# A change to a kernel

A Trainium2 kernel in raw Bass. Each change is traced through the code before it is run; then its result is given, and at the end why.

## The inputs

From the reference program:

~~~python
kernel_name = 'mk_decoder_preln_d2_seqx_r8_e20e03'
~~~

The reference program's inputs, by name, type and shape:

~~~text
x: float32 [64, 128, 128]
ctx_1024: float32 [64, 120, 128]
fside_BxS2_0: float32 [64, 120]
L0_attn_Wq: float32 [128, 128]
L0_attn_Wk: float32 [128, 128]
L0_attn_Wv: float32 [128, 128]
L0_attn_Wp: float32 [128, 128]
L0_attn_bp: float32 [128]
L0_xattn_Wq: float32 [128, 128]
L0_xattn_bq: float32 [128]
L0_xattn_Wk: float32 [128, 128]
L0_xattn_bk: float32 [128]
L0_xattn_Wv: float32 [128, 128]
L0_xattn_bv: float32 [128]
L0_xattn_Wo: float32 [128, 128]
L0_xattn_bo: float32 [128]
L0_ffn_Wm: float32 [128, 128]
L0_ffn_bm: float32 [128]
L0_ffn_expert_emb: float32 [16, 16]
L0_ffn_W1: float32 [16, 16, 64]
L0_ffn_b1: float32 [16, 64]
L0_ffn_W2: float32 [16, 64, 16]
L0_ffn_b2: float32 [16, 16]
L0_ffn_Wo: float32 [128, 128]
L0_ffn_bo: float32 [128]
L1_attn_wq: float32 [128, 128]
L1_attn_bq: float32 [128]
L1_attn_wk: float32 [128, 128]
L1_attn_bk: float32 [128]
L1_attn_wv: float32 [128, 128]
L1_attn_bv: float32 [128]
L1_attn_wo: float32 [128, 128]
L1_attn_bo: float32 [128]
L1_attn_rot_cos: float32 [512, 4]
L1_attn_rot_sin: float32 [512, 4]
L1_xattn_in_proj_weight: float32 [384, 128]
L1_xattn_in_proj_bias: float32 [384]
L1_xattn_out_proj_weight: float32 [128, 128]
L1_xattn_out_proj_bias: float32 [128]
L1_ffn_norm_scale: float32 [128]
L1_ffn_w_router: float32 [8, 128]
L1_ffn_w_up: float32 [8, 512, 128]
L1_ffn_w_down: float32 [8, 128, 256]
~~~

## The kernel

This version passes the check below. Parts that the changes do not touch are left out, as marked.

~~~python
import math
from contextlib import ExitStack
import concourse.bass as bass
from concourse import mybir
F32, F32R = mybir.dt.float32, mybir.dt.float32r
ACT = mybir.ActivationFunctionType
ALU = mybir.AluOpType
AX = mybir.AxisListType
BATCH, SEQ, EMB, CTX = 64, 128, 128, 120
HEADS, HD = 16, 8
G = 2
class Step:
    def __init__(self, i, off):
        self.i, self.off, self.static, self.ring = i, off, isinstance(i, int), off % 2
    def back(self, n):
        return Step(self.i, self.off - n)
    def count(self, per_step, plus):
        return self.i * (2 * per_step) + (self.off * per_step + plus)
    def half(self, per_use, uses=0):
        return self.i * per_use + (self.off // 2 + uses) * per_use
# ... lines 21 to 24 left out
def need(eng, sem, value):
    if not isinstance(value, int) or value > 0:
        eng.wait_ge(sem, value)
# ... lines 28 to 41 left out
def attention_phase(nc, kind, tag, x_sb, const, stacks, dram):
    cross = kind in ("cross", "weighted")
    linear, scrambled, weighted = kind == "linear", kind == "scrambled", kind == "weighted"
    keys = CTX if cross else SEQ
    kn, qn = G * keys, G * SEQ
    scale = 1.0 if linear else 1.0 / math.sqrt(EMB if kind == "cross" else HD)
    q_blocks, k_stack, q_hi, k_blocks = stacks["q_blocks"], stacks["k_stack"], stacks["q_hi"], stacks["k_blocks"]
    steps_n = BATCH // G
    uses = [("xnT", 0), ("q", 0), ("k", 0), ("v", 0)]
    if cross:
        uses = [("maxT", 2), ("ctxT", 0)] + uses
    if scrambled:
        uses = [("maxT", 2)] + uses + [("vback", 1)]
    uses += [("y1", 3), ("y0", 2)]
    pos = {name: n for n, (name, _) in enumerate(uses)}
    n_max, n_sp, n_pool, n_shift = (4, 8, 4, 4) if scrambled else (5, 8, 7, 1)
    ctx = ExitStack()
    with ctx:
        def sb(name, shape, dt=F32):
            return ctx.enter_context(nc.sbuf_tensor(f"{tag}_{name}", shape, dt))
# ... lines 62 to 64 left out
        wq, wk, wv = sb("wq", [128, EMB]), sb("wk", [128, EMB]), sb("wv", [128, EMB])
        wo, bo = sb("wo", [128, 4, EMB]), sb("bo", [128, EMB])
        bq, bk, bv = sb("bq", [128, 1]), sb("bk", [128, 1]), sb("bv", [128, EMB])
        stats, mv = sb("stats", [128, 2, G, 6]), sb("mv", [128, 2, G, 2])
        logvar, rstd = sb("logvar", [128, 2, G]), sb("rstd", [128, 2, G])
        xn, lnT = sb("xn", [128, 2, G, EMB]), sb("lnT", [128, 2, qn])
        q_parts, k_parts = sb("q_parts", [128, 2, 2, qn], F32R), sb("k_parts", [128, 2, 2, kn], F32R)
        v_raw, v_sb = sb("v_raw", [128, 2, G, EMB]), sb("v", [128, 2, G, EMB])
        if cross:
            ctx_in, ctxT = sb("ctx_in", [128, 2, G, EMB]), sb("ctxT", [128, 2, kn])
        if linear:
            feat = sb("feat", [128, 2, 2, 3, qn])
        else:
            negmax, negmaxT = sb("negmax", [128, 2, 16 * G]), sb("negmaxT", [16 if scrambled else 16 * G, 2, 16 * G * HD if scrambled else SEQ], F32R)
        if scrambled:
            vT, v_stack = sb("vT", [128, 2, qn]), sb("v_stack", [32, 4 * qn])
            k_placed, q_placed, v_placed = sb("k_placed", [128, 2, 4 * qn], F32R), sb("q_placed", [32, 2, 4 * qn], F32R), sb("v_placed", [32, 2, 4 * qn])
            rot, raw, raw_b = sb("rot", [128, 2, 4]), sb("raw", [128, 2, EMB]), sb("raw_b", [1, 2, EMB])
            rope_tmp, rot_b = sb("rope_tmp", [128, 2, 4, 16]), sb("rot_b", [1, 2, EMB])
# ... lines 84 to 90 stand in the diff
        passed = {eng.engine: sem(f"passed_{name}") for name, eng in (("dve", nc.vector), ("pool", nc.gpsimd), ("pe", nc.tensor), ("sp", nc.sync))}
        weights_in, stats_done, mv_done = sem("weights_in"), sem("stats_done"), sem("mv_done")
        logvar_done, rstd_done, xn_done, x_biased = sem("logvar_done"), sem("rstd_done"), sem("xn_done"), sem("x_biased")
        xnT_mm, q_mm, k_mm, v_mm = sem("xnT_mm"), sem("q_mm"), sem("k_mm"), sem("v_mm")
        lnT_ready, vraw_ready, v_ready = sem("lnT_ready"), sem("vraw_ready"), sem("v_ready")
        qhi_ready, qlo_ready, khi_ready, klo_ready = sem("qhi_ready"), sem("qlo_ready"), sem("khi_ready"), sem("klo_ready")
        stack_sp, stack_pool = sem2("stack_sp"), sem2("stack_pool")
        scoresT_mm, probs_ready, values_mm = sem("scoresT_mm"), sem("probs_ready"), sem("values_mm")
        logden_ready, recip_ready, attended_ready = sem("logden_ready"), sem("recip_ready"), sem("attended_ready")
        y_mm, y_added = sem("y_mm"), sem("y_added")
        if cross:
            ctx_loaded, ctxT_mm, ctxT_ready = sem2("ctx_loaded"), sem("ctxT_mm"), sem("ctxT_ready")
        if linear:
            feat_act, feat_done = sem("feat_act"), sem("feat_done")
        else:
            max_in, shift_in = sem2("max_in"), sem2("shift_in")
            scores_mm, max_done, maxT_mm, maxT_ready = sem("scores_mm"), sem("max_done"), sem("maxT_mm"), sem("maxT_ready")
        if scrambled:
            max_spread_done, queries_made = sem("max_spread_done"), sem("queries_made")
            vT_ready, vback_mm, v_in = sem("vT_ready"), sem("vback_mm"), sem2("v_in")
            k_in, k_in_pool, q_in = sem2("k_in"), sem2("k_in_pool"), sem2("q_in")
            q_grouped, k_grouped, v_grouped = sem("q_grouped"), sem("k_grouped"), sem("v_grouped")
            rope_in, rope_mul, rope_add, rope_done = sem("rope_in"), sem("rope_mul"), sem("rope_add"), sem("rope_done")
        def head(tile, g, b, n):
            return tile[:, (g * G + b) * n:(g * G + b + 1) * n]
        def heads4(tile, g, b, n):
            if scrambled:
                at = 16 * g + 8 * b
                return tile.rearrange("p j (f q) -> p j f q", f=16)[:, :, :, at:at + 8]
            return tile[:, :, (g * G + b) * n:(g * G + b + 1) * n]
        def rows_of(parts, r, part, j):
            return raw_words(parts[:, r, part, 64 * j:64 * j + 64] if scrambled else parts[32 * j:32 * j + 32, r, part, :])
        def grouped(tile):
# ... lines 124 to 129 stand in the diff
            lead = 5
            loops = (steps_n - lead) // 2
            for t in range(lead):
                body(Step(0, t))
            if before_loop:
                before_loop()
            with eng.Fori(0, loops) as i:
                for u in range(2):
                    body(Step(i, lead + u))
            for t in range(lead + 2 * loops, steps_n + 3):
                body(Step(0, t))
        n_weights = 8 if not linear else 5
        def pass_waits(eng):
            eng.sem_inc(passed[eng.engine], 1)
        with nc.Block() as block:
            @block.sync
            def _(sp):
                sp.dma_start(raw[:, 0, :] if scrambled else wq[:], dram["wq"]).then_inc(weights_in, 16)
                sp.dma_start(raw[:, 1, :] if scrambled else wk[:], dram["wk"]).then_inc(weights_in, 16)
                sp.dma_start(wv[:], dram["wv"]).then_inc(weights_in, 16)
# ... lines 150 to 233 left out
                            pool.tensor_tensor(den_w[:keys, r], const["ones"][:keys, 0:32].unsqueeze(1).broadcast_to([keys, G, 32]),
                                               a.broadcast_to([keys, G, 32]), ALU.mult).then_inc(v_ready, 1)
# ... lines 236 to 239 left out
            def _(act):
# ... lines 241 to 244 left out
                def rstd_of(s):
                    act.wait_ge(mv_done, s.count(1, 1))
                    act.activation(logvar[:, s.ring, :], mv[:, s.ring, :, 1], ACT.Ln, bias=const["eps_ln"][:]).then_inc(logvar_done, 1)
                    act.wait_ge(logvar_done, s.count(1, 1))
                    need(act, xn_done, s.count(1, -1))
                    act.activation(rstd[:, s.ring, :], logvar[:, s.ring, :], ACT.Exp, scale=-0.5).then_inc(rstd_done, 1)
                def recip_of(s, b):
                    act.wait_ge(values_mm, s.count(8, 4 * b + 4))
                    need(act, recip_ready, s.count(2, b - 1))
                    act.activation(logden[:, b, :], den_ps[:], ACT.Ln, bias=const["eps_den" if linear else "zero"][:]).then_inc(logden_ready, 1)
# ... lines 255 to 260 stand in the diff
                    r = t.ring
                    if not linear and live(C):
                        act.wait_ge(maxT_mm, C.count(1, 1))
                        need(act, shift_in[C.ring], C.half(16 * n_shift))
                        act.activation(negmaxT[:, C.ring, :], misc[0][0:negmaxT.shape[0], 0:negmaxT.shape[2]], ACT.Copy).then_inc(maxT_ready, 1)
                        act.wait_ge(maxT_ready, C.count(1, 1))
                        need(act, scoresT_mm, C.back(1).count(8, 0))
                        if scrambled:
                            for j in range(4):
                                act.dma_start(raw_words(q_blocks[C.ring][96:97, j, :]), raw_words(negmaxT[:, C.ring, 32 * G * j:32 * G * (j + 1)])) \
# ... lines 271 to 281 stand in the diff
                            need(act, v_mm, t.count(1, -1))
                            act.activation(ctxT[:, r, :], misc[pos["ctxT"] % 2][:, 0:kn], ACT.Copy).then_inc(ctxT_ready, 1)
                        bank = misc[pos["xnT"] % 2]
                        act.wait_ge(xnT_mm, t.count(1, 1))
                        need(act, v_mm, t.count(1, -1))
                        if scrambled:
                            for b in range(G):
                                act.activation(lnT[:, r, :].rearrange("p (j g b r) -> p b g j r", j=4, g=4, b=G)[:, b],
# ... lines 290 to 329 stand in the diff
                dve.wait_ge(weights_in, 16 * n_weights)
                if scrambled:
                    ident = const["ident"][:]
                    dve.tensor_reduce(out=query_f[:], in_=ident.rearrange("p (f r) -> p f r", r=8), axis=AX.X, op=ALU.max).then_inc(queries_made, 1)
                    dve.tensor_reduce(out=query_r[:], in_=ident.rearrange("p (f r) -> p r f", r=8), axis=AX.X, op=ALU.max).then_inc(queries_made, 1)
                    dve.wait_ge(rope_in, 32)
# ... lines 336 to 354 left out
                def stats_of(s):
                    for b in range(G):
                        dve.bn_stats(stats[:, s.ring, b, :], row_block(s, b)).then_inc(stats_done, 1)
                    dve.wait_ge(stats_done, s.count(G, G))
                    pass_waits(dve)
                    for b in range(G):
                        last = dve.bn_aggr(mv[:, s.ring, b, :], stats[:, s.ring, b, :])
                    last.then_inc(mv_done, 1)
                def normalise(s):
                    dve.wait_ge(rstd_done, s.count(1, 1))
                    dve.wait_ge(mv_done, s.count(1, 1))
                    need(dve, xnT_mm, s.count(1, -1))
                    for b in range(G):
                        last = dve.tensor_scalar(xn[:, s.ring, b, :], row_block(s, b), mv[:, s.ring, b, 0:1], rstd[:, s.ring, b:b + 1],
                                                 ALU.subtract, ALU.mult)
                    last.then_inc(xn_done, 1)
                def add_y(s, b):
                    dve.wait_ge(y_mm, s.count(2, b + 1))
                    dve.wait_ge(x_biased, s.count(1, 1))
                    dve.tensor_tensor(row_block(s, b), misc[1 - b][:, 0:EMB], row_block(s, b), ALU.add).then_inc(y_added, 1)
                def attend(s, b):
                    dve.wait_ge(recip_ready, s.count(2, b + 1))
                    need(dve, y_mm, s.count(2, b - 1))
                    def view(tile, order):
                        return tile.rearrange(f"p (j {order}) -> p j f r", j=4, f=16) if scrambled else tile
# ... lines 380 to 458 stand in the diff
                pe.wait_ge(weights_in, 16 * n_weights)
                if scrambled:
                    pe.wait_ge(rope_done, 1)
                rows = 96 if linear else 97
                def used(name, s):
                    if name in ("q", "k") and linear:
                        return feat_act, s.count(2, 1 + (name == "k"))
# ... lines 466 to 473 left out
                def take_bank(name, s):
                    at = pos[name]
                    while True:
# ... lines 477 to 482 left out
                        before, lag = uses[at]
                        if live(s.back(lag)):
                            pe.wait_ge(*used(before, s.back(lag)))
                            return
                def project_out(s, b, t):
                    pe.wait_ge(attended_ready, s.count(2, b + 1))
                    take_bank(f"y{b}", t)
# ... lines 490 to 579 stand in the diff
                    take_bank(uses[1][0], Step(0, 5))
                run_steps(pe, step, before_loop)
GF = 4
TOK = GF * SEQ
class ExpertPhase:
    def __init__(self, nc, ctx, tag):
        self.nc, self.ctx, self.tag, self.steps_n = nc, ctx, tag, BATCH // GF
        self.sem = Semaphores(nc, ctx, tag)
    def sb(self, name, shape, dt=F32):
        return self.ctx.enter_context(self.nc.sbuf_tensor(f"{self.tag}_{name}", shape, dt))
    def live(self, s):
        return not s.static or 0 <= s.off < self.steps_n
    def run_steps(self, eng, body):
# ... lines 593 to 600 left out
def experts_phase(nc, x_sb, const, ins):
    NH, NE, D, I = 8, 16, 16, 64
    with ExitStack() as ctx:
        ph = ExpertPhase(nc, ctx, "f0")
        sb, sem, live = ph.sb, ph.sem, ph.live
# ... lines 606 to 616 left out
        xn, lnT = sb("xn", [128, GF, EMB]), sb("lnT", [128, TOK])
# ... lines 618 to 628 left out
        banks = [ctx.enter_context(nc.psum_tensor(f"f0_bank{n}", [128, 512], F32)) for n in range(7)]
        hid_ps, exp_ps, spread_ps, comb_ps, misc = banks[0:2], banks[2:4], banks[4], banks[5], banks[6]
        stack_free = sem("stack_free")
        stats_seen, loaded, zeroed, w1_split, prepared = sem("stats_seen"), sem("loaded"), sem("zeroed"), sem("w1_split"), sem("prepared")
        stats_done, mv_done, logvar_done, rstd_done, xn_done, x_biased = (sem(n) for n in (
            "stats_done", "mv_done", "logvar_done", "rstd_done", "xn_done", "x_biased"))
        xnT_mm, lnT_ready, h_mm, hT_ready, hhi_ready, hlo_ready = (sem(n) for n in (
            "xnT_mm", "lnT_ready", "h_mm", "hT_ready", "hhi_ready", "hlo_ready"))
# ... lines 637 to 653 left out
        with nc.Block() as block:
# ... lines 655 to 697 left out
            def _(act):
                act.wait_ge(prepared, 1)
                def rstd_of(s):
                    act.wait_ge(mv_done, s.count(1, 1))
                    act.activation(logvar[:, s.ring, :], mv[:, s.ring, :, 1], ACT.Ln, bias=const["eps_ln"][:]).then_inc(logvar_done, 1)
                    act.wait_ge(logvar_done, s.count(1, 1))
                    act.activation(rstd[:, s.ring, :], logvar[:, s.ring, :], ACT.Exp, scale=-0.5).then_inc(rstd_done, 1)
                act.preload_act_table_set("natural_log_exp_and_others")
                rstd_of(Step(0, 0))
                def step(t):
                    M = t.back(1)
# ... lines 709 to 737 left out
            def _(dve):
                dve.wait_ge(prepared, 1)
                dve.tensor_copy(spread[:].rearrange("p a (e o) -> p (a e) o", o=16), const["ident"][:].unsqueeze(2).broadcast_to([128, 128, 16]))
# ... lines 741 to 754 left out
                def normalise(s):
                    dve.wait_ge(rstd_done, s.count(1, 1))
                    dve.wait_ge(mv_done, s.count(1, 1))
                    need(dve, xnT_mm, s.count(1, 0))
                    for b in range(GF):
                        last = dve.tensor_scalar(xn[:, b, :], row_block(s, b), mv[:, s.ring, b, 0:1], rstd[:, s.ring, b:b + 1], ALU.subtract, ALU.mult)
                    last.then_inc(xn_done, 1)
# ... lines 762 to 773 left out
                def step(t):
                    M, O = t.back(1), t.back(2)
# ... lines 776 to 907 left out
        sb, sem, live = ph.sb, ph.sem, ph.live
# ... lines 909 to 914 left out
        xn, xr = sb("xn", [128, GF, EMB]), sb("xr", [128, GF, EMB])
# ... lines 916 to 922 left out
        gate_ps, u_ps, y_ps, misc = banks[0:2], banks[2:4], banks[4:6], banks[6]
        stats_seen, loaded, prepared, w_split, rest_seq = sem("stats_seen"), sem("loaded"), sem("prepared"), sem("w_split"), sem("rest_seq")
        stats_done, mv_done, logvar_done, rstd_done, xn_done, xr_done, skip_added = (sem(n) for n in (
            "stats_done", "mv_done", "logvar_done", "rstd_done", "xn_done", "xr_done", "skip_added"))
# ... lines 927 to 954 left out
                def rstd_of(s):
                    act.wait_ge(mv_done, s.count(1, 1))
                    act.activation(logvar[:, s.ring, 0, :], mv[:, s.ring, :, 1], ACT.Ln, bias=const["eps_ln"][:])
                    act.activation(logvar[:, s.ring, 1, :], mv[:, s.ring, :, 1], ACT.Ln, bias=eps_both[:], scale=1.0 + 1e-6).then_inc(logvar_done, 1)
                    act.wait_ge(logvar_done, s.count(1, 1))
                    act.activation(rstd[:, s.ring, :, :], logvar[:, s.ring, :, :], ACT.Exp, scale=-0.5).then_inc(rstd_done, 1)
# ... lines 961 to 1153 left out
    def sb(name, shape, dt=F32):
        return ctx.enter_context(nc.sbuf_tensor(name, shape, dt))
    x_sb = sb("x_sb", [128, BATCH, EMB])
    const = {name: sb(f"const_{name}", shape) for name, shape in (
        ("ident", [128, 128]), ("ones", [128, 128]), ("causal", [128, 128]), ("eps_ln", [128, 1]), ("eps_den", [128, 1]),
        ("eps_rms", [128, 1]), ("zero", [128, 1]), ("abundance", [128, BATCH]))}
# ... lines 1160 to 1183 left out
    def sb(name, shape):
        return ctx.enter_context(nc.sbuf_tensor(f"{tag}_{name}", shape, F32R))
    stacks = {
        "q_blocks": [sb(f"q_blocks{r}", [128, 4, 4 * G * SEQ]) for r in range(2)],
        "k_blocks": [sb(f"k_blocks{r}", [128, 4, 4 * G * SEQ]) for r in range(2)],
        "k_stack": [sb(f"k_stack{r}", [128, 4 * G * SEQ]) for r in range(2)],
        "q_hi": [sb(f"q_hi{r}", [128, 4 * G * SEQ]) for r in range(2)],
# ... lines 1191 to 1209 left out
        x_sb, const = setup_constants(nc, ctx, ins)
# ... lines 1211 to 1249 left out
    for tag, (wq, wk, wv, wo, bq, bk, bv, bo) in {
        "c0": [a[f"L0_xattn_{n}"] for n in ("Wq", "Wk", "Wv", "Wo", "bq", "bk", "bv", "bo")],
        "c1": [w[:128], w[128:256], w[256:], wo, b[:128], b[128:256], b[256:], bo],
    }.items():
# ... lines 1254 to 1274 left out
~~~

## The check

Each version is built for the chip and then run in the instruction-level simulator with its race detector on. The run must end, and the outputs must be finite and agree with the reference within bounds. A version can fail by a data race, a semaphore race, a deadlock, NaN or inf, wrong values, a read of memory that it has not written, or a refusal by the build. The simulator fills memory that was never written with NaN and refuses most reads of bytes that still belong to an earlier tile.

## Change 1, to the kernel above

~~~diff
--- before.py
+++ after.py
@@ -84,7 +84,7 @@
             query_f, query_r, max_spread = sb("query_f", [128, 16], F32R), sb("query_r", [128, 8]), sb("max_spread", [128, 16 * G, 8], F32R)
         if weighted:
             den_w = sb("den_w", [128, 2, G, 32])
-        probs = sb("probs", [128, 4, 512])
+        probs = sb("probs", [128, 8, 512])
         logden, recip, attended = sb("logden", [128, 2, 512]), sb("recip", [128, 2, 512]), sb("attended", [128, 2, 512])
         banks = [ctx.enter_context(nc.psum_tensor(f"{tag}_bank{n}", [128, 512], F32)) for n in range(8)]
         misc, score_ps, scoreT_ps, out_ps, den_ps = banks[0:2], banks[2:4], banks[4:6], banks[6], banks[7]
@@ -124,6 +124,7 @@
             return tile.rearrange("p (q f r) -> p q f r", f=16, r=8)
         def placed(tile):
             return tile.rearrange("p (f q r) -> p q f r", f=16, r=8)
+        SLOTS = 10
         def live(s):
             return not s.static or 0 <= s.off < steps_n
         def run_steps(eng, body, before_loop=None):
@@ -255,6 +256,35 @@
                     act.wait_ge(logden_ready, s.count(2, b + 1))
                     need(act, attended_ready, s.count(2, b - 1))
                     act.activation(recip[:, b, :], logden[:, b, :], ACT.Exp, scale=-1.0).then_inc(recip_ready, 1)
+                def high_parts(t):
+                    r = t.ring
+                    for w, (mm, hi, parts, bias, n) in enumerate(((q_mm, qhi_ready, q_parts, bq, qn), (k_mm, khi_ready, k_parts, bk, kn))):
+                        src = misc[(pos["q"] + w) % 2][:, 0:n]
+                        act.wait_ge(mm, t.count(1, 1))
+                        if linear:
+                            need(act, feat_done, t.back(2).count(2, w + 1))
+                            act.activation(feat[:, r, w, 0, :], src, ACT.Exp)
+                            act.activation(feat[:, r, w, 1, :], src, ACT.Relu).then_inc(feat_act, 1)
+                            act.wait_ge(feat_done, t.count(2, w + 1))
+                            src = feat[:, r, w, 2, :]
+                        need(act, stack_sp[r], t.half(16 * n_sp))
+                        need(act, stack_pool[r], t.half(16 * n_pool))
+                        if not linear:
+                            need(act, max_in[r], t.half(16 * n_max))
+                        if scrambled:
+                            need(act, q_in[r], t.half(16 * 4))
+                            need(act, k_in[r], t.half(16 * 4))
+                            need(act, k_in_pool[r], t.half(16 * 8))
+                        act.activation(parts[:, r, 0, :], src, ACT.Identity, bias=const["zero"][:] if linear else bias[:]).then_inc(hi, 1)
+                def place_values(t):
+                    act.wait_ge(vT_ready, t.count(1, 1))
+                    need(act, v_grouped, t.count(1, -1))
+                    for j in range(4):
+                        act.dma_start(v_placed[8 * j:8 * j + 8, t.ring, :], vT[:, t.ring, 64 * j:64 * j + 64]).then_inc(v_in[t.ring], 16)
+                def group_q(t):
+                    act.wait_ge(q_in[t.ring], t.half(16 * 4, 1))
+                    need(act, scores_mm, t.back(1).count(8, 0))
+                    act.activation(grouped(q_hi[t.ring][0:32, :]), placed(q_placed[:, t.ring, :]), ACT.Copy).then_inc(q_grouped, 1)
                 rstd_of(Step(0, 0))
                 def step(t):
                     C = t.back(2)
@@ -271,11 +301,6 @@
                                     .then_inc(shift_in[C.ring], 16)
                         else:
                             act.dma_start(raw_words(q_blocks[C.ring][96:97, :, :]), raw_words(negmaxT[:, C.ring, :])).then_inc(shift_in[C.ring], 16)
-                    if scrambled and live(t.back(1)):
-                        B = t.back(1)
-                        act.wait_ge(q_in[B.ring], B.half(16 * 4, 1))
-                        need(act, scores_mm, B.back(1).count(8, 0))
-                        act.activation(grouped(q_hi[B.ring][0:32, :]), placed(q_placed[:, B.ring, :]), ACT.Copy).then_inc(q_grouped, 1)
                     if live(t):
                         if cross:
                             act.wait_ge(ctxT_mm, t.count(1, 1))
@@ -290,40 +315,24 @@
                                                bank[:, b * SEQ:(b + 1) * SEQ].rearrange("p (g j r) -> p g j r", g=4, j=4), ACT.Copy).then_inc(lnT_ready, 1)
                         else:
                             act.activation(lnT[:, r, :], bank[:, 0:qn], ACT.Copy).then_inc(lnT_ready, G)
-                        for w, (mm, hi, parts, bias, n) in enumerate(((q_mm, qhi_ready, q_parts, bq, qn), (k_mm, khi_ready, k_parts, bk, kn))):
-                            src = misc[(pos["q"] + w) % 2][:, 0:n]
-                            act.wait_ge(mm, t.count(1, 1))
-                            if linear:
-                                need(act, feat_done, t.back(2).count(2, w + 1))
-                                act.activation(feat[:, r, w, 0, :], src, ACT.Exp)
-                                act.activation(feat[:, r, w, 1, :], src, ACT.Relu).then_inc(feat_act, 1)
-                                act.wait_ge(feat_done, t.count(2, w + 1))
-                                src = feat[:, r, w, 2, :]
-                            need(act, stack_sp[r], t.half(16 * n_sp))
-                            need(act, stack_pool[r], t.half(16 * n_pool))
-                            if not linear:
-                                need(act, max_in[r], t.half(16 * n_max))
-                            if scrambled:
-                                need(act, q_in[r], t.half(16 * 4))
-                                need(act, k_in[r], t.half(16 * 4))
-                                need(act, k_in_pool[r], t.half(16 * 8))
-                            act.activation(parts[:, r, 0, :], src, ACT.Identity, bias=const["zero"][:] if linear else bias[:]).then_inc(hi, 1)
-                        if scrambled:
-                            act.wait_ge(vT_ready, t.count(1, 1))
-                            need(act, v_grouped, t.count(1, -1))
-                            for j in range(4):
-                                act.dma_start(v_placed[8 * j:8 * j + 8, r, :], vT[:, r, 64 * j:64 * j + 64]).then_inc(v_in[r], 16)
-                    if live(t.back(-1)):
-                        rstd_of(t.back(-1))
-                    if live(C):
-                        for n in range(8):
-                            if not linear:
-                                act.wait_ge(scoresT_mm, C.count(8, n + 1))
-                                need(act, values_mm, C.count(8, n - 3))
-                                act.activation(probs[:keys, n % 4, :], scoreT_ps[n % 2][:keys, :], ACT.Exp, scale=scale).then_inc(probs_ready, 1)
-                            if n == 5:
-                                recip_of(C, 0)
-                        recip_of(C, 1)
+                    for slot in range(SLOTS):
+                        n = slot - 2
+                        if not linear and live(C) and n >= 0:
+                            act.wait_ge(scoresT_mm, C.count(8, n + 1))
+                            need(act, values_mm, C.count(8, n - 7))
+                            act.activation(probs[:keys, n, :], scoreT_ps[n % 2][:keys, :], ACT.Exp, scale=scale).then_inc(probs_ready, 1)
+                        if slot == 2 and live(t.back(3)):
+                            recip_of(t.back(3), 1)
+                        if slot == 4 and live(t):
+                            high_parts(t)
+                        if slot == 6 and scrambled and live(t):
+                            place_values(t)
+                        if slot == 6 and live(t.back(-1)):
+                            rstd_of(t.back(-1))
+                        if slot == 7 and live(C):
+                            recip_of(C, 0)
+                        if slot == 9 and scrambled and live(t):
+                            group_q(t)
                 run_steps(act, step)
             @block.vector
             def _(dve):
@@ -380,79 +389,96 @@
                     dve.tensor_tensor(view(attended[:, b, :], "r f"), view(out_ps[:], "f r"), view(recip[:, b, :], "f r"), ALU.mult).then_inc(attended_ready, 1)
                 stats_of(Step(0, 0))
                 normalise(Step(0, 0))
+                def low_parts(t):
+                    r = t.ring
+                    for w, (hi, lo, parts, bias, n) in enumerate(((qhi_ready, qlo_ready, q_parts, bq, qn), (khi_ready, klo_ready, k_parts, bk, kn))):
+                        if linear:
+                            dve.wait_ge(feat_act, t.count(2, w + 1))
+                            dve.scalar_tensor_tensor(out=feat[:, r, w, 2, :], in0=feat[:, r, w, 0, :], scalar=1.0, in1=feat[:, r, w, 1, :],
+                                                     op0=ALU.min, op1=ALU.add).then_inc(feat_done, 1)
+                            dve.wait_ge(feat_done, t.count(2, w + 1))
+                            dve.wait_ge(hi, t.count(1, 1))
+                            dve.tensor_tensor(parts[:, r, 1, :], feat[:, r, w, 2, :], parts[:, r, 0, :], ALU.subtract).then_inc(lo, 1)
+                        else:
+                            dve.wait_ge(hi, t.count(1, 1))
+                            dve.scalar_tensor_tensor(out=parts[:, r, 1, :], in0=misc[(pos["q"] + w) % 2][:, 0:n], scalar=bias[:],
+                                                     in1=parts[:, r, 0, :], op0=ALU.add, op1=ALU.subtract).then_inc(lo, 1)
+                def take_values(t):
+                    r = t.ring
+                    bank = misc[pos["v"] % 2]
+                    dve.wait_ge(v_mm, t.count(1, 1))
+                    if scrambled:
+                        need(dve, v_in[r], t.half(16 * 4))
+                        dve.tensor_scalar(vT[:, r, :], bank[:, 0:qn], bv[:, 0:1], None, ALU.add).then_inc(vT_ready, 1)
+                    else:
+                        src = bank[:keys, 0:G * EMB].rearrange("p (b e) -> p b e", b=G)
+                        need(dve, v_ready, t.count(1, -1))
+                        if linear:
+                            dve.tensor_copy(v_raw[:keys, r], src).then_inc(vraw_ready, 1)
+                        else:
+                            dve.tensor_tensor(v_raw[:keys, r], src, bv[:keys].unsqueeze(1).broadcast_to([keys, G, EMB]), ALU.add).then_inc(vraw_ready, 1)
+                def group_values(B):
+                    dve.wait_ge(v_in[B.ring], B.half(16 * 4, 1))
+                    need(dve, vback_mm, B.count(1, 0))
+                    dve.tensor_copy(grouped(v_stack[:]), placed(v_placed[:, B.ring, :])).then_inc(v_grouped, 1)
+                def group_keys(B):
+                    dve.wait_ge(k_in[B.ring], B.half(16 * 4, 1))
+                    dve.wait_ge(k_in_pool[B.ring], B.half(16 * 8, 1))
+                    need(dve, scoresT_mm, B.back(1).count(8, 0))
+                    dve.tensor_copy(grouped(k_stack[B.ring][0:96, :]), placed(k_placed[0:96, B.ring, :])).then_inc(k_grouped, 1)
+                def take_values_back(B):
+                    dve.wait_ge(vback_mm, B.count(1, 1))
+                    need(dve, values_mm, B.back(1).count(8, 0))
+                    dve.tensor_copy(v_sb[:, B.ring].rearrange("p b e -> p (b e)"), misc[pos["vback"] % 2][:, 0:G * EMB]).then_inc(v_ready, 1)
+                def maximum(B, n):
+                    b, g = divmod(n, 4)
+                    dve.wait_ge(scores_mm, B.count(8, n + 1))
+                    if n == 0:
+                        need(dve, maxT_mm, B.count(1, -1))
+                    dve.tensor_reduce(out=negmax[:, B.ring, :].rearrange("p (j q) -> p j q", j=4)[:, :, g * G + b],
+                                      in_=score_ps[n % 2][:, 0:4 * keys].rearrange("p (j k) -> p j k", j=4),
+                                      axis=AX.X, op=ALU.max, negate=True).then_inc(max_done, 1)
+                def spread_maxima(B):
+                    dve.wait_ge(max_done, B.count(8, 8))
+                    dve.wait_ge(queries_made, 2)
+                    need(dve, maxT_mm, B.count(1, 0))
+                    dve.tensor_tensor(max_spread[:], negmax[:, B.ring, :].unsqueeze(2).broadcast_to([128, 16 * G, 8]),
+                                      query_r[:].unsqueeze(1).broadcast_to([128, 16 * G, 8]), ALU.mult).then_inc(max_spread_done, 1)
+                def mask(C, n):
+                    dve.wait_ge(scoresT_mm, C.count(8, n + 1))
+                    need(dve, values_mm, C.count(8, n - 7))
+                    dve.tensor_tensor(probs[:, n, :].rearrange("p (j c) -> p j c", j=4), scoreT_ps[n % 2][:].rearrange("p (j c) -> p j c", j=4),
+                                      const["causal"][:].unsqueeze(1).broadcast_to([128, 4, SEQ]), ALU.mult).then_inc(probs_ready, 1)
                 def step(t):
                     B, C, D = t.back(1), t.back(2), t.back(3)
-                    r = t.ring
-                    if scrambled and live(B):
-                        dve.wait_ge(v_in[B.ring], B.half(16 * 4, 1))
-                        need(dve, vback_mm, B.count(1, 0))
-                        dve.tensor_copy(grouped(v_stack[:]), placed(v_placed[:, B.ring, :])).then_inc(v_grouped, 1)
-                    if live(t.back(-1)):
-                        stats_of(t.back(-1))
-                    if live(t):
-                        for w, (hi, lo, parts, bias, n) in enumerate(((qhi_ready, qlo_ready, q_parts, bq, qn), (khi_ready, klo_ready, k_parts, bk, kn))):
-                            if linear:
-                                dve.wait_ge(feat_act, t.count(2, w + 1))
-                                dve.scalar_tensor_tensor(out=feat[:, r, w, 2, :], in0=feat[:, r, w, 0, :], scalar=1.0, in1=feat[:, r, w, 1, :],
-                                                         op0=ALU.min, op1=ALU.add).then_inc(feat_done, 1)
-                                dve.wait_ge(feat_done, t.count(2, w + 1))
-                                dve.wait_ge(hi, t.count(1, 1))
-                                dve.tensor_tensor(parts[:, r, 1, :], feat[:, r, w, 2, :], parts[:, r, 0, :], ALU.subtract).then_inc(lo, 1)
-                            else:
-                                dve.wait_ge(hi, t.count(1, 1))
-                                dve.scalar_tensor_tensor(out=parts[:, r, 1, :], in0=misc[(pos["q"] + w) % 2][:, 0:n], scalar=bias[:],
-                                                         in1=parts[:, r, 0, :], op0=ALU.add, op1=ALU.subtract).then_inc(lo, 1)
-                        bank = misc[pos["v"] % 2]
-                        dve.wait_ge(v_mm, t.count(1, 1))
-                        if scrambled:
-                            need(dve, v_in[r], t.half(16 * 4))
-                            dve.tensor_scalar(vT[:, r, :], bank[:, 0:qn], bv[:, 0:1], None, ALU.add).then_inc(vT_ready, 1)
-                        else:
-                            src = bank[:keys, 0:G * EMB].rearrange("p (b e) -> p b e", b=G)
-                            need(dve, v_ready, t.count(1, -1))
-                            if linear:
-                                dve.tensor_copy(v_raw[:keys, r], src).then_inc(vraw_ready, 1)
-                            else:
-                                dve.tensor_tensor(v_raw[:keys, r], src, bv[:keys].unsqueeze(1).broadcast_to([keys, G, EMB]), ALU.add).then_inc(vraw_ready, 1)
-                    if scrambled and live(B):
-                        dve.wait_ge(vback_mm, B.count(1, 1))
-                        need(dve, values_mm, B.back(1).count(8, 0))
-                        dve.tensor_copy(v_sb[:, B.ring].rearrange("p b e -> p (b e)"), misc[pos["vback"] % 2][:, 0:G * EMB]).then_inc(v_ready, 1)
-                    if live(D):
-                        add_y(D, 1)
-                    for n in range(8):
-                        b, g = divmod(n, 4)
-                        if live(C) and n == 6:
+                    for slot in range(SLOTS):
+                        if not linear and live(B) and slot < 8:
+                            maximum(B, slot)
+                        if linear and live(C) and slot >= 2:
+                            mask(C, slot - 2)
+                        if slot == 0 and live(D):
+                            add_y(D, 0)
+                        if slot == 1 and scrambled and live(B):
+                            group_values(B)
+                        if slot == 3 and live(D):
+                            attend(D, 1)
+                        if slot == 4 and live(t):
+                            low_parts(t)
+                        if slot == 5 and live(t):
+                            take_values(t)
+                        if slot == 5 and scrambled and live(B):
+                            take_values_back(B)
+                        if slot == 5 and live(t.back(-1)):
+                            stats_of(t.back(-1))
+                        if slot == 6 and live(D):
+                            add_y(D, 1)
+                        if slot == 7 and live(t.back(-1)):
+                            normalise(t.back(-1))
+                        if slot == 7 and scrambled and live(B):
+                            spread_maxima(B)
+                            group_keys(B)
+                        if slot == 8 and live(C):
                             attend(C, 0)
-                        if not linear and live(B):
-                            dve.wait_ge(scores_mm, B.count(8, n + 1))
-                            if n == 0:
-                                need(dve, maxT_mm, B.count(1, -1))
-                            dve.tensor_reduce(out=negmax[:, B.ring, :].rearrange("p (j q) -> p j q", j=4)[:, :, g * G + b],
-                                              in_=score_ps[n % 2][:, 0:4 * keys].rearrange("p (j k) -> p j k", j=4),
-                                              axis=AX.X, op=ALU.max, negate=True).then_inc(max_done, 1)
-                        if scrambled and live(B) and n == 7:
-                            dve.wait_ge(max_done, B.count(8, 8))
-                            dve.wait_ge(queries_made, 2)
-                            need(dve, maxT_mm, B.count(1, 0))
-                            dve.tensor_tensor(max_spread[:], negmax[:, B.ring, :].unsqueeze(2).broadcast_to([128, 16 * G, 8]),
-                                              query_r[:].unsqueeze(1).broadcast_to([128, 16 * G, 8]), ALU.mult).then_inc(max_spread_done, 1)
-                        if linear and live(C):
-                            dve.wait_ge(scoresT_mm, C.count(8, n + 1))
-                            need(dve, values_mm, C.count(8, n - 3))
-                            dve.tensor_tensor(probs[:, n % 4, :].rearrange("p (j c) -> p j c", j=4),
-                                              scoreT_ps[n % 2][:].rearrange("p (j c) -> p j c", j=4),
-                                              const["causal"][:].unsqueeze(1).broadcast_to([128, 4, SEQ]), ALU.mult).then_inc(probs_ready, 1)
-                    if live(t.back(-1)):
-                        normalise(t.back(-1))
-                    if scrambled and live(B):
-                        dve.wait_ge(k_in[B.ring], B.half(16 * 4, 1))
-                        dve.wait_ge(k_in_pool[B.ring], B.half(16 * 8, 1))
-                        need(dve, scoresT_mm, B.back(1).count(8, 0))
-                        dve.tensor_copy(grouped(k_stack[B.ring][0:96, :]), placed(k_placed[0:96, B.ring, :])).then_inc(k_grouped, 1)
-                    if live(C):
-                        add_y(C, 0)
-                        attend(C, 1)
                 run_steps(dve, step)
             @block.tensor
             def _(pe):
@@ -490,90 +516,115 @@
                     for j in range(4):
                         last = pe.matmul(misc[1 - b][:, 0:EMB], attended[:, b, j * SEQ:(j + 1) * SEQ], wo[:, j, :], start=(j == 0), stop=(j == 3))
                     last.then_inc(y_mm, 1)
+                def transpose_maxima(C, t):
+                    take_bank("maxT", t)
+                    if scrambled:
+                        pe.wait_ge(queries_made, 2)
+                        pe.wait_ge(max_spread_done, C.count(1, 1))
+                        pe.matmul(misc[0][0:16, 0:16 * G * 8], query_f[:], max_spread[:].rearrange("p q r -> p (q r)"), start=True, stop=True).then_inc(maxT_mm, 1)
+                    else:
+                        pe.wait_ge(max_done, C.count(8, 8))
+                        pe.transpose(misc[0][0:16 * G, 0:SEQ], negmax[:, C.ring, :], const["ident"][:]).then_inc(maxT_mm, 1)
+                def transpose_inputs(t):
+                    r = t.ring
+                    if cross:
+                        pe.wait_ge(ctx_loaded[r], t.half(16, 1))
+                        take_bank("ctxT", t)
+                        for b in range(G):
+                            last = pe.transpose(misc[pos["ctxT"] % 2][:, b * CTX:(b + 1) * CTX], ctx_in[:CTX, r, b, :], const["ident"][:CTX, :CTX])
+                        last.then_inc(ctxT_mm, 1)
+                    pe.wait_ge(xn_done, t.count(1, 1))
+                    take_bank("xnT", t)
+                    for b in range(G):
+                        last = pe.transpose(misc[pos["xnT"] % 2][:, b * SEQ:(b + 1) * SEQ], xn[:, r, b, :], const["ident"][:])
+                    last.then_inc(xnT_mm, 1)
+                def project_qk(t):
+                    r = t.ring
+                    pe.wait_ge(lnT_ready, t.count(G, G))
+                    take_bank("q", t)
+                    pe.matmul(misc[pos["q"] % 2][:, 0:qn], wq[:], lnT[:, r, :], start=True, stop=True).then_inc(q_mm, 1)
+                    if cross:
+                        pe.wait_ge(ctxT_ready, t.count(1, 1))
+                    take_bank("k", t)
+                    pe.matmul(misc[pos["k"] % 2][:, 0:kn], wk[:], (ctxT if cross else lnT)[:, r, :], start=True, stop=True).then_inc(k_mm, 1)
+                def project_v(t):
+                    r = t.ring
+                    source = ctxT if cross else lnT
+                    take_bank("v", t)
+                    bank = misc[pos["v"] % 2]
+                    if scrambled:
+                        pe.matmul(bank[:, 0:qn], wv[:], lnT[:, r, :], start=True, stop=True).then_inc(v_mm, 1)
+                    else:
+                        for b in range(G):
+                            last = pe.matmul(bank[:keys, b * EMB:(b + 1) * EMB], source[:, r, b * keys:(b + 1) * keys], wv[:], start=True, stop=True)
+                        last.then_inc(v_mm, 1)
+                def transpose_values(B, t):
+                    pe.wait_ge(v_grouped, B.count(1, 1))
+                    take_bank("vback", t)
+                    pass_waits(pe)
+                    for b in range(G):
+                        for g in range(4):
+                            at = b * EMB + 32 * g
+                            last = pe.transpose(misc[pos["vback"] % 2][:, at:at + 32], head(v_stack[:], g, b, SEQ), const["ident"][:32, :32])
+                    last.then_inc(vback_mm, 1)
+                def scores(B, n):
+                    b, g = divmod(n, 4)
+                    if n == 0:
+                        pe.wait_ge(max_in[B.ring], B.half(16 * n_max, 1))
+                        if scrambled:
+                            pe.wait_ge(q_grouped, B.count(1, 1))
+                    need(pe, max_done, B.count(8, n - 1))
+                    pe.matmul(score_ps[n % 2][:, 0:4 * keys], head(q_hi[B.ring][:], g, b, SEQ), heads4(k_blocks[B.ring][:], g, b, keys),
+                              start=True, stop=True).then_inc(scores_mm, 1)
+                def scores_transposed(C, n):
+                    b, g = divmod(n, 4)
+                    if n == 0:
+                        pe.wait_ge(stack_sp[C.ring], C.half(16 * n_sp, 1))
+                        pe.wait_ge(stack_pool[C.ring], C.half(16 * n_pool, 1))
+                        if not linear:
+                            pe.wait_ge(shift_in[C.ring], C.half(16 * n_shift, 1))
+                        if scrambled:
+                            pe.wait_ge(k_grouped, C.count(1, 1))
+                    need(pe, probs_ready, C.count(8, n - 1))
+                    pe.matmul(scoreT_ps[n % 2][:keys, :], head(k_stack[C.ring][0:rows], g, b, keys), heads4(q_blocks[C.ring][0:rows], g, b, SEQ),
+                              start=True, stop=True).then_inc(scoresT_mm, 1)
+                def values(s, b):
+                    if b == 0:
+                        pe.wait_ge(v_ready, s.count(1, 1))
+                    need(pe, attended_ready, s.count(2, b))
+                    need(pe, logden_ready, s.count(2, b))
+                    pe.wait_ge(probs_ready, s.count(8, 4 * b + 4))
+                    for g in range(4):
+                        rows_g = slice(32 * g, 32 * g + 32)
+                        pe.matmul(out_ps[rows_g, :], v_sb[:keys, s.ring, b, rows_g], probs[:keys, 4 * b + g, :], start=True, stop=True, tile_position=(0, 32 * g))
+                    for g in range(4):
+                        rows_g = slice(32 * g, 32 * g + 32)
+                        ones = den_w[:keys, s.ring, b, :] if weighted else const["ones"][:keys, 0:32]
+                        pe.matmul(den_ps[rows_g, :], ones, probs[:keys, 4 * b + g, :], start=True, stop=True, tile_position=(0, 32 * g)).then_inc(values_mm, 1)
                 def step(t):
                     B, C, D = t.back(1), t.back(2), t.back(3)
-                    r = t.ring
-                    if not linear and live(C):
-                        take_bank("maxT", t)
-                        if scrambled:
-                            pe.wait_ge(queries_made, 2)
-                            pe.wait_ge(max_spread_done, C.count(1, 1))
-                            pe.matmul(misc[0][0:16, 0:16 * G * 8], query_f[:], max_spread[:].rearrange("p q r -> p (q r)"), start=True, stop=True).then_inc(maxT_mm, 1)
-                        else:
-                            pe.wait_ge(max_done, C.count(8, 8))
-                            pe.transpose(misc[0][0:16 * G, 0:SEQ], negmax[:, C.ring, :], const["ident"][:]).then_inc(maxT_mm, 1)
-                    if live(t):
-                        if cross:
-                            pe.wait_ge(ctx_loaded[r], t.half(16, 1))
-                            take_bank("ctxT", t)
-                            for b in range(G):
-                                last = pe.transpose(misc[pos["ctxT"] % 2][:, b * CTX:(b + 1) * CTX], ctx_in[:CTX, r, b, :], const["ident"][:CTX, :CTX])
-                            last.then_inc(ctxT_mm, 1)
-                        pe.wait_ge(xn_done, t.count(1, 1))
-                        take_bank("xnT", t)
-                        for b in range(G):
-                            last = pe.transpose(misc[pos["xnT"] % 2][:, b * SEQ:(b + 1) * SEQ], xn[:, r, b, :], const["ident"][:])
-                        last.then_inc(xnT_mm, 1)
-                        pe.wait_ge(lnT_ready, t.count(G, G))
-                        take_bank("q", t)
-                        pe.matmul(misc[pos["q"] % 2][:, 0:qn], wq[:], lnT[:, r, :], start=True, stop=True).then_inc(q_mm, 1)
-                        source = ctxT if cross else lnT
-                        if cross:
-                            pe.wait_ge(ctxT_ready, t.count(1, 1))
-                        take_bank("k", t)
-                        pe.matmul(misc[pos["k"] % 2][:, 0:kn], wk[:], source[:, r, :], start=True, stop=True).then_inc(k_mm, 1)
-                        take_bank("v", t)
-                        bank = misc[pos["v"] % 2]
-                        if scrambled:
-                            pe.matmul(bank[:, 0:qn], wv[:], lnT[:, r, :], start=True, stop=True).then_inc(v_mm, 1)
-                        else:
-                            for b in range(G):
-                                last = pe.matmul(bank[:keys, b * EMB:(b + 1) * EMB], source[:, r, b * keys:(b + 1) * keys], wv[:], start=True, stop=True)
-                            last.then_inc(v_mm, 1)
-                    if scrambled and live(B):
-                        pe.wait_ge(v_grouped, B.count(1, 1))
-                        take_bank("vback", t)
-                        pass_waits(pe)
-                        for b in range(G):
-                            for g in range(4):
-                                at = b * EMB + 32 * g
-                                last = pe.transpose(misc[pos["vback"] % 2][:, at:at + 32], head(v_stack[:], g, b, SEQ), const["ident"][:32, :32])
-                        last.then_inc(vback_mm, 1)
-                    if live(D):
-                        project_out(D, 1, t)
-                    for n in range(10):
-                        b, g = divmod(n, 4)
-                        if n < 8 and not linear and live(B):
-                            if n == 0:
-                                pe.wait_ge(max_in[B.ring], B.half(16 * n_max, 1))
-                                if scrambled:
-                                    pe.wait_ge(q_grouped, B.count(1, 1))
-                            need(pe, max_done, B.count(8, n - 1))
-                            pe.matmul(score_ps[n % 2][:, 0:4 * keys], head(q_hi[B.ring][:], g, b, SEQ), heads4(k_blocks[B.ring][:], g, b, keys),
-                                      start=True, stop=True).then_inc(scores_mm, 1)
-                        if n < 8 and live(C):
-                            if n == 0:
-                                pe.wait_ge(stack_sp[C.ring], C.half(16 * n_sp, 1))
-                                pe.wait_ge(stack_pool[C.ring], C.half(16 * n_pool, 1))
-                                if not linear:
-                                    pe.wait_ge(shift_in[C.ring], C.half(16 * n_shift, 1))
-                                pe.wait_ge(v_ready, C.count(1, 1))
-                                if scrambled:
-                                    pe.wait_ge(k_grouped, C.count(1, 1))
-                            need(pe, probs_ready, C.count(8, n - 1))
-                            pe.matmul(scoreT_ps[n % 2][:keys, :], head(k_stack[C.ring][0:rows], g, b, keys), heads4(q_blocks[C.ring][0:rows], g, b, SEQ),
-                                      start=True, stop=True).then_inc(scoresT_mm, 1)
-                        if n >= 2 and live(C):
-                            b, g = divmod(n - 2, 4)
-                            pe.wait_ge(probs_ready, C.count(8, n - 1))
-                            if g == 0:
-                                need(pe, attended_ready, C.count(2, b))
-                                need(pe, logden_ready, C.count(2, b))
-                            rows_g = slice(32 * g, 32 * g + 32)
-                            pe.matmul(out_ps[rows_g, :], v_sb[:keys, C.ring, b, rows_g], probs[:keys, g, :], start=True, stop=True, tile_position=(0, 32 * g))
-                            ones = den_w[:keys, C.ring, b, :] if weighted else const["ones"][:keys, 0:32]
-                            pe.matmul(den_ps[rows_g, :], ones, probs[:keys, g, :], start=True, stop=True, tile_position=(0, 32 * g)).then_inc(values_mm, 1)
-                        if n == 8 and live(C):
+                    for slot in range(SLOTS):
+                        if slot == 0 and not linear and live(C):
+                            transpose_maxima(C, t)
+                        if not linear and live(B) and slot < 8:
+                            scores(B, slot)
+                        if live(C) and slot >= 2:
+                            scores_transposed(C, slot - 2)
+                        if slot == 0 and live(t):
+                            transpose_inputs(t)
+                        if slot == 1 and live(D):
+                            values(D, 1)
+                        if slot == 3 and live(t):
+                            project_qk(t)
+                        if slot == 4 and live(t):
+                            project_v(t)
+                        if slot == 4 and scrambled and live(B):
+                            transpose_values(B, t)
+                        if slot == 5 and live(D):
+                            project_out(D, 1, t)
+                        if slot == 6 and live(C):
+                            values(C, 0)
+                        if slot == 9 and live(C):
                             project_out(C, 0, t)
                 def before_loop():
                     take_bank(uses[0][0], Step(0, 5))
~~~

### Trace

1. Hunks in order.
 - `probs` grows from 4 to 8 slots.
 - `SLOTS = 10` is added.
 - ACT: `high_parts`, `place_values` and `group_q` become functions. `group_q` moves from step B to slot 9 of step t. `recip_of(.,1)` moves to the next step, slot 2.
 - DVE: the work is spread over slots. `add_y(.,0)` moves from the end of step s+2 to slot 0 of step s+3, and `attend(.,1)` to slot 3 of step s+3.
 - PE: the same spreading. `values` runs per batch half, with `values(D,1)` in slot 1 and `values(C,0)` in slot 6; `project_out(C,0,t)` is in slot 9.
 - `before_loop` stays as it was.

2. Space. The scrambled phase is the largest. `x_sb` is 32768 B per partition, the constants about 2 KiB and the printed stacks 81920. The phase's own printed buffers come to about 87600 with `probs` at 16384. The sum is near 204300 B against about 208 KiB (about 212800 B) usable, so the printed buffers leave about 8.3 KiB. Lines 62 to 64 and 1191 to 1209 are not shown. The printed buffers fit.

3. `probs` reuse. Does slot n get overwritten before the previous step reads it? The writer has `need(act, values_mm, C.count(8, n - 7))`. For n=0 this is 8(C-1)+1, the first den matmul of `values(C-1,0)`, issued after all four out matmuls of that half. The Trainium skill's tensor-engine page says matmuls complete in program order, so those reads are over. For n=4 the value is 8(C-1)+5, in `values(C-1,1)`, and for n=7 it is 8C. The reuse is guarded.

4. `out_ps` and `den_ps`. `values(s,b)` waits `attended_ready` and `logden_ready` at 2s+b. DVE increments in the order attend(s,0) in step s+2 slot 8, then attend(s,1) in step s+3 slot 3. ACT's order matches: slot 7, then slot 2 of the next step. `attended[:, 1]` is rewritten after `y_mm` 2s, which is y1(s-1). These counts agree.

5. `v_sb` in the scrambled phase. `take_values_back(B)` waits `values_mm` at 8(B-1), which includes `values(D,1)` in slot 1 of the same step, with D = B-2. PE issues that before slot 4. The other kinds write `v_sb` in code that is left out; nothing is assumed about it.

6. PSUM `misc` order within a PE step. The cross list is maxT, ctxT, xnT, q, k, v, y1, y0 at positions 0 to 7. The new program order is slot 0 (maxT, ctxT, xnT), slot 3 (q, k), slot 4 (v), slot 5 (y1), slot 9 (y0), which is the list's order. Position 7 is bank 1, and `misc[1 - b]` with b=0 is also bank 1.

7. `y_added` order. DVE does add_y(D,0) in slot 0 and add_y(D,1) in slot 6, giving 2D+1, then 2D+2, as the counts expect. The increment for y0 of a given s now arrives one step later than before, in DVE's step s+3.

8. Does a steady-state step tolerate that lateness? In step t, PE slot 0 runs `transpose_maxima`, then `scores(B, 0)`, and only then `transpose_inputs(t)`, whose `take_bank("ctxT", t)` waits for y0 of D in bank 1. DVE slot 0 runs `maximum(B, 0)` first, satisfied by that `scores(B, 0)`, and then `add_y(D, 0)`. The order on PE lets DVE through, so the steady state advances.

9. The first trips, with `lead = 5`. PE runs `body(Step(0, t))` for t=0..4, then `before_loop()`, then the loop starting at step 5. `before_loop` does `take_bank(uses[0][0], Step(0, 5))` and `take_bank(uses[1][0], Step(0, 5))`.
 - For the cross phase `uses[0]` is maxT in bank 0. Its previous user is y1 of step 4 with lag 3, so y1 of s=1, done by DVE in step 4 slot 6. That wait is met.
 - `uses[1]` is ctxT at position 1, bank 1. The last earlier user of bank 1 is y0 of step 4, with lag 2: Step(0, 4).back(2) is s=2, and it is live.

10. What does that second wait ask for? The body of `used` for y0 and the middle of `take_bank` are left out. The reader of a y bank is `add_y`, whose only increment is `y_added`, and the printed lines `before, lag = uses[at]`, `pe.wait_ge(*used(before, s.back(lag)))` ask for the reader of y0 at s=2. That is `y_added` at 2·2+1 = 5.

11. DVE's count by the end of step 4: step 3 has D=0 and adds 1 and 2; step 4 has D=1 and adds 3 and 4. The fifth is `add_y(Step 2, 0)` in step 5 slot 0. In the version before the change `add_y(C, 0)` stood at the end of step 4 with C=2, so the value was reached without anything from PE's step 5.

12. Can DVE get to the fifth add in step 5? The slot body starts with `if not linear and live(B) and slot < 8: maximum(B, slot)`, and only after it `if slot == 0 and live(D): add_y(D, 0)`. With B=4, `maximum` does `dve.wait_ge(scores_mm, B.count(8, n + 1))`, which is 33. PE has issued scores for B up to 3 by the end of step 4, since step 4 runs B=3, so `scores_mm` stands at 32. The 33rd comes from `scores(B, 0)` in PE's step 5, which lies after `before_loop`.

13. The cycle is therefore: PE in `before_loop` waits for `y_added` 5; DVE in step 5 slot 0 waits for `scores_mm` 33 before it adds; PE issues that score only after `before_loop`. No other engine increments either semaphore in the printed code. It does not depend on timing.

14. Which phases meet it? The scrambled phase has xnT at position 1 and y0 at position 7, so the same wait results. A linear phase has no `maximum`, and its slot 0 starts at `add_y`, so it gets by. The cross phase c0 has scores and meets the cycle.

15. Other places, briefly. `group_q(t)` in slot 9 waits for `q_in` of t, whose DMAs are in lines left out. `rstd_of` in ACT slot 6 follows `stats_of` in DVE slot 5 and precedes `normalise` in slot 7, with no cycle. `place_values` in slot 6 follows `vT_ready` from DVE slot 5.

16. Weighing: reuse of buffers and banks looks guarded in the printed lines. The cycle at the entry of PE's loop holds on every schedule in a phase with maxima, provided the hidden `used` names `y_added` for y0. The forecast is a hang at the fifth step of the first such phase.

Verdict before the run: it deadlocks (chance of passing: 6 in 100).

### Result

The version deadlocked.

~~~text
DeadlockException: Deadlock detected!
simulate(): machine quiescent with 5 timeline(s) still parked — deadlock:
  Core 0: DVE waits for PE, PE waits for DVE.
  The program has branches, so an instruction said to be still to come may never run.
  Core 0: DVE is stuck at I-18643 (FusedRegOps, just before kernel.py:438): c0_scores_mm (Sem145) is 32 and must be >= 33. PE I-3827 (Matmult, kernel.py:577) would add 1, but comes 7 instructions after I-3804, where PE is stuck; 31 more instructions would add to it.
  Core 0: PE is stuck at I-3804 (RegisterMove, just after kernel.py:517): c0_y_added (Sem136) is 4 and must be >= 5. DVE I-3214 (TensorTensor, kernel.py:383) would add 1, but comes 5 instructions after I-18643, where DVE is stuck; 11 more instructions would add to it.
  Core 0: ACT is stuck at I-18637 (FusedRegOps, just before kernel.py:295): c0_maxT_mm (Sem147) is 3 and must be >= 4. PE I-3818 (Matmult, kernel.py:527) would add 1, but comes 4 instructions after I-3804, where PE is stuck; 4 more instructions would add to it.
  Core 0: SP is stuck at I-2164 (DMACopy, kernel.py:187): c0_qhi_ready (Sem121) is 5 and must be >= 6. ACT I-2702 (Activation, kernel.py:278) would add 1, but comes 27 instructions after I-18637, where ACT is stuck; 2 more instructions would add to it.
  Core 0: PL is stuck at I-2328 (EventSemaphore, just before kernel.py:238): c0_values_mm (Sem131) is 20 and must be >= 24. PE I-3857 (Matmult, kernel.py:603) would add 1, but comes 23 instructions after I-3804, where PE is stuck; 43 more instructions would add to it.
~~~

## Trying a fix

Step 13 found it: PE's `c0_y_added` 4 of 5 needs `add_y(D, 0)`, parked behind DVE's `c0_scores_mm` 32 of 33. The add's own `y_mm` comes from PE's previous step, so putting it before `maximum(B, 0)` cures every phase and keeps `before_loop`.

~~~diff
--- before.py
+++ after.py
@@ -453,10 +453,10 @@
                     B, C, D = t.back(1), t.back(2), t.back(3)
                     for slot in range(SLOTS):
+                        if slot == 0 and live(D):
+                            add_y(D, 0)
                         if not linear and live(B) and slot < 8:
                             maximum(B, slot)
                         if linear and live(C) and slot >= 2:
                             mask(C, slot - 2)
-                        if slot == 0 and live(D):
-                            add_y(D, 0)
                         if slot == 1 and scrambled and live(B):
                             group_values(B)
~~~

At step 5 `add_y(Step 2, 0)` needs `y_mm` 5, which PE issues in step 4 slot 9, so `y_added` reaches 5 before DVE waits for any score of step 5. Counts, order of adds and space stay unchanged. The remaining risk is a second fault in left-out SP or Pool lines, most likely in the scrambled phase, which this run never reached; the printed waits there show no cycle. Chance of passing: 76 in 100.

The patched version passed the check.

The run confirms the cure: the deadlock is gone and no second fault showed in the simulator; the patched version was not run on a chip. `add_y` also waits for `x_biased`, whose increment stands in left-out lines; the passing run shows that this wait is met at the new place too. The program's order changes, and the wait in `before_loop` stays. It gives up only the freedom of `maximum(B, 0)` to run before `add_y(D, 0)` in slot 0. Another place, not run here, is the end of DVE's step, `add_y(C, 0)` after `attend(C, 0)`, which takes back that one move.

## Why change 1 failed

The rule, from the code, is that each engine meets its waits in its own order, so a wait hoisted before PE's loop must be met by work that, together with every wait ahead of it on its own engine, needs nothing PE issues after the hoisted wait. The earlier kernel had the same `before_loop`, but its addition at the end of step 4 needed nothing from PE's step 5. A chip would hang too: the Trainium skill's hang page names unsatisfiable semaphore waits as a cause.

The trace in hindsight. The forecast of a deadlock was right, and steps 9 to 13 decided it; those steps hold.

Step 10 rested on the left-out parts of `used` and `take_bank`; the message naming `c0_y_added` settles that doubt. Step 2's space doubt is settled by the program reaching the simulator. Step 14's claim about the scrambled phase is not settled by the message, which reports c0 alone; it rests on the printed order of DVE's slot 0. Step 15 left `group_q`'s DMAs open; the patched version passed with that placement unchanged.

To carry over. When work moves from the end of one pipeline step to the next, look for waits hoisted outside the step body, such as a pre-loop bank wait. Check that neither the moved increment nor any wait ahead of it on its own engine needs, directly or through another engine, something the waiting engine issues only after that wait.
